# Replacing the row gathers of six 1000-row embedding tables with one-hot matmul lookups, with features reordered and SBUF buffers shared

A Trainium2 kernel in raw Bass, reviewed for correctness before it was run.

## The reference

~~~python
import numpy as np
import jax
import jax.numpy as jnp
def _softmax(x, axis=-1):
    return jax.nn.softmax(x, axis=axis)
def _gelu(x):
    return jax.nn.gelu(x, approximate=True)
def _silu(x):
    return jax.nn.silu(x)
def _sigmoid(x):
    return jax.nn.sigmoid(x)
def _layernorm(x, axis=-1, eps=1e-05):
    m = jnp.mean(x, axis=axis, keepdims=True)
    v = jnp.var(x, axis=axis, keepdims=True)
    return (x - m) / jnp.sqrt(v + eps)
def _scatter_add(tgt, idx, src, axis=0):
    return tgt.at[idx].add(src)
def _segment_sum(src, seg, n):
    return jax.ops.segment_sum(src, seg, n)
kernel_name = 'mk_dlrm_tower_d1_rec_r8_0fd68d'
def setup_inputs(seed: int=0):
    np.random.seed(seed)
    _w = jnp.asarray
    def _rec_inputs():
        import jax
        import jax.numpy as jnp
        _tk = jax.random.key(seed)
        dense_ctx = jax.random.normal(jax.random.fold_in(_tk, 190), (512, 16), jnp.float32)
        ids = jnp.stack([jax.random.randint(jax.random.fold_in(_tk, 200 + f), (512,), 0, v, jnp.int32) for f, v in enumerate([1000, 1000, 1000, 12500, 125000, 12500, 12500, 1250, 12500, 12500, 12500, 12500, 12500, 12500, 125000, 1000, 1000, 12500, 1250, 12500, 1250, 12500, 12500, 1250, 12500, 1000, 1000, 1000, 1000, 1000, 12500, 12500])], axis=1)
        tbl_0 = 0.05 * jax.random.normal(jax.random.fold_in(_tk, 500 + 0), (1000, 64), jnp.float32)
        tbl_1 = 0.05 * jax.random.normal(jax.random.fold_in(_tk, 500 + 1), (1000, 64), jnp.float32)
        tbl_2 = 0.05 * jax.random.normal(jax.random.fold_in(_tk, 500 + 2), (1000, 64), jnp.float32)
        tbl_3 = 0.05 * jax.random.normal(jax.random.fold_in(_tk, 500 + 3), (12500, 64), jnp.float32)
        tbl_4 = 0.05 * jax.random.normal(jax.random.fold_in(_tk, 500 + 4), (125000, 64), jnp.float32)
        tbl_5 = 0.05 * jax.random.normal(jax.random.fold_in(_tk, 500 + 5), (12500, 64), jnp.float32)
        tbl_6 = 0.05 * jax.random.normal(jax.random.fold_in(_tk, 500 + 6), (12500, 64), jnp.float32)
        tbl_7 = 0.05 * jax.random.normal(jax.random.fold_in(_tk, 500 + 7), (1250, 64), jnp.float32)
        tbl_8 = 0.05 * jax.random.normal(jax.random.fold_in(_tk, 500 + 8), (12500, 64), jnp.float32)
        tbl_9 = 0.05 * jax.random.normal(jax.random.fold_in(_tk, 500 + 9), (12500, 64), jnp.float32)
        tbl_10 = 0.05 * jax.random.normal(jax.random.fold_in(_tk, 500 + 10), (12500, 64), jnp.float32)
        tbl_11 = 0.05 * jax.random.normal(jax.random.fold_in(_tk, 500 + 11), (12500, 64), jnp.float32)
        tbl_12 = 0.05 * jax.random.normal(jax.random.fold_in(_tk, 500 + 12), (12500, 64), jnp.float32)
        tbl_13 = 0.05 * jax.random.normal(jax.random.fold_in(_tk, 500 + 13), (12500, 64), jnp.float32)
        tbl_14 = 0.05 * jax.random.normal(jax.random.fold_in(_tk, 500 + 14), (125000, 64), jnp.float32)
        tbl_15 = 0.05 * jax.random.normal(jax.random.fold_in(_tk, 500 + 15), (1000, 64), jnp.float32)
        tbl_16 = 0.05 * jax.random.normal(jax.random.fold_in(_tk, 500 + 16), (1000, 64), jnp.float32)
        tbl_17 = 0.05 * jax.random.normal(jax.random.fold_in(_tk, 500 + 17), (12500, 64), jnp.float32)
        tbl_18 = 0.05 * jax.random.normal(jax.random.fold_in(_tk, 500 + 18), (1250, 64), jnp.float32)
        tbl_19 = 0.05 * jax.random.normal(jax.random.fold_in(_tk, 500 + 19), (12500, 64), jnp.float32)
        tbl_20 = 0.05 * jax.random.normal(jax.random.fold_in(_tk, 500 + 20), (1250, 64), jnp.float32)
        tbl_21 = 0.05 * jax.random.normal(jax.random.fold_in(_tk, 500 + 21), (12500, 64), jnp.float32)
        tbl_22 = 0.05 * jax.random.normal(jax.random.fold_in(_tk, 500 + 22), (12500, 64), jnp.float32)
        tbl_23 = 0.05 * jax.random.normal(jax.random.fold_in(_tk, 500 + 23), (1250, 64), jnp.float32)
        tbl_24 = 0.05 * jax.random.normal(jax.random.fold_in(_tk, 500 + 24), (12500, 64), jnp.float32)
        tbl_25 = 0.05 * jax.random.normal(jax.random.fold_in(_tk, 500 + 25), (1000, 64), jnp.float32)
        tbl_26 = 0.05 * jax.random.normal(jax.random.fold_in(_tk, 500 + 26), (1000, 64), jnp.float32)
        tbl_27 = 0.05 * jax.random.normal(jax.random.fold_in(_tk, 500 + 27), (1000, 64), jnp.float32)
        tbl_28 = 0.05 * jax.random.normal(jax.random.fold_in(_tk, 500 + 28), (1000, 64), jnp.float32)
        tbl_29 = 0.05 * jax.random.normal(jax.random.fold_in(_tk, 500 + 29), (1000, 64), jnp.float32)
        tbl_30 = 0.05 * jax.random.normal(jax.random.fold_in(_tk, 500 + 30), (12500, 64), jnp.float32)
        tbl_31 = 0.05 * jax.random.normal(jax.random.fold_in(_tk, 500 + 31), (12500, 64), jnp.float32)
        _rk = jax.random.fold_in(_tk, 7)
        W_top1 = 0.0441942 * jax.random.normal(jax.random.fold_in(_tk, 801), (512, 512), jnp.float32)
        W_top2 = 0.0441942 * jax.random.normal(jax.random.fold_in(_tk, 802), (512, 256), jnp.float32)
        W_top3 = 0.0625 * jax.random.normal(jax.random.fold_in(_tk, 803), (256, 1), jnp.float32)
        b_top1 = jnp.zeros((512,), jnp.float32)
        b_top2 = jnp.zeros((256,), jnp.float32)
        return (dense_ctx, ids, tbl_0, tbl_1, tbl_2, tbl_3, tbl_4, tbl_5, tbl_6, tbl_7, tbl_8, tbl_9, tbl_10, tbl_11, tbl_12, tbl_13, tbl_14, tbl_15, tbl_16, tbl_17, tbl_18, tbl_19, tbl_20, tbl_21, tbl_22, tbl_23, tbl_24, tbl_25, tbl_26, tbl_27, tbl_28, tbl_29, tbl_30, tbl_31, W_top1, b_top1, W_top2, b_top2, W_top3)
    dense_ctx, ids, tbl_0, tbl_1, tbl_2, tbl_3, tbl_4, tbl_5, tbl_6, tbl_7, tbl_8, tbl_9, tbl_10, tbl_11, tbl_12, tbl_13, tbl_14, tbl_15, tbl_16, tbl_17, tbl_18, tbl_19, tbl_20, tbl_21, tbl_22, tbl_23, tbl_24, tbl_25, tbl_26, tbl_27, tbl_28, tbl_29, tbl_30, tbl_31, W_top1, b_top1, W_top2, b_top2, W_top3 = _rec_inputs()
    def _L0_rec_setup():
        import jax, jax.numpy as jnp
        import numpy as np
        B, F, E = (512, 32, 64)
        P = F * (F - 1) // 2
        key = jax.random.key(seed)
        k1, k2 = jax.random.split(key)
        x = jax.random.normal(k1, (B, F, E), dtype=jnp.float32)
        kernel = jax.random.normal(k2, (E, P, E), dtype=jnp.float32) * 0.05
        return {'x': x, 'kernel': kernel}
    _L0_rec_all = _L0_rec_setup()
    _L0_rec_in = {k: v for k, v in _L0_rec_all.items() if k in ('kernel',)}
    del _L0_rec_all
    return {'dense_ctx': dense_ctx, 'ids': ids, 'tbl_0': tbl_0, 'tbl_1': tbl_1, 'tbl_2': tbl_2, 'tbl_3': tbl_3, 'tbl_4': tbl_4, 'tbl_5': tbl_5, 'tbl_6': tbl_6, 'tbl_7': tbl_7, 'tbl_8': tbl_8, 'tbl_9': tbl_9, 'tbl_10': tbl_10, 'tbl_11': tbl_11, 'tbl_12': tbl_12, 'tbl_13': tbl_13, 'tbl_14': tbl_14, 'tbl_15': tbl_15, 'tbl_16': tbl_16, 'tbl_17': tbl_17, 'tbl_18': tbl_18, 'tbl_19': tbl_19, 'tbl_20': tbl_20, 'tbl_21': tbl_21, 'tbl_22': tbl_22, 'tbl_23': tbl_23, 'tbl_24': tbl_24, 'tbl_25': tbl_25, 'tbl_26': tbl_26, 'tbl_27': tbl_27, 'tbl_28': tbl_28, 'tbl_29': tbl_29, 'tbl_30': tbl_30, 'tbl_31': tbl_31, 'W_top1': W_top1, 'b_top1': b_top1, 'W_top2': W_top2, 'b_top2': b_top2, 'W_top3': W_top3, 'L0_rec_kernel': _L0_rec_in['kernel']}
def reference(dense_ctx, ids, tbl_0, tbl_1, tbl_2, tbl_3, tbl_4, tbl_5, tbl_6, tbl_7, tbl_8, tbl_9, tbl_10, tbl_11, tbl_12, tbl_13, tbl_14, tbl_15, tbl_16, tbl_17, tbl_18, tbl_19, tbl_20, tbl_21, tbl_22, tbl_23, tbl_24, tbl_25, tbl_26, tbl_27, tbl_28, tbl_29, tbl_30, tbl_31, W_top1, b_top1, W_top2, b_top2, W_top3, L0_rec_kernel):
    import jax
    import jax.numpy as jnp
    def _L0_rec_ref(x, kernel):
        import jax, jax.numpy as jnp
        import numpy as np
        B, F, E = (512, 32, 64)
        P = F * (F - 1) // 2
        nf = x.shape[1]
        row_idx, col_idx = np.triu_indices(nf, k=1)
        p = x[:, row_idx, :]
        q = x[:, col_idx, :]
        kp = jnp.einsum('bpe,fpe,bpf->bp', p, kernel, q)
        return kp
    e = jnp.stack([tbl_0[ids[:, 0]], tbl_1[ids[:, 1]], tbl_2[ids[:, 2]], tbl_3[ids[:, 3]], tbl_4[ids[:, 4]], tbl_5[ids[:, 5]], tbl_6[ids[:, 6]], tbl_7[ids[:, 7]], tbl_8[ids[:, 8]], tbl_9[ids[:, 9]], tbl_10[ids[:, 10]], tbl_11[ids[:, 11]], tbl_12[ids[:, 12]], tbl_13[ids[:, 13]], tbl_14[ids[:, 14]], tbl_15[ids[:, 15]], tbl_16[ids[:, 16]], tbl_17[ids[:, 17]], tbl_18[ids[:, 18]], tbl_19[ids[:, 19]], tbl_20[ids[:, 20]], tbl_21[ids[:, 21]], tbl_22[ids[:, 22]], tbl_23[ids[:, 23]], tbl_24[ids[:, 24]], tbl_25[ids[:, 25]], tbl_26[ids[:, 26]], tbl_27[ids[:, 27]], tbl_28[ids[:, 28]], tbl_29[ids[:, 29]], tbl_30[ids[:, 30]], tbl_31[ids[:, 31]]], axis=1)
    z = _L0_rec_ref(e, L0_rec_kernel)
    z = z.reshape(z.shape[0], -1)
    h = jnp.concatenate([z, dense_ctx], axis=1)
    h = jnp.maximum(h @ W_top1 + b_top1, 0.0)
    h = jnp.maximum(h @ W_top2 + b_top2, 0.0)
    y = h @ W_top3
    return y
_drawn_inputs = setup_inputs
def setup_inputs(seed=0):
    import zlib
    import numpy as np
    out = dict(_drawn_inputs(seed))
    spreads = {'b_top1': (0.0, 0.1), 'b_top2': (0.0, 0.1)}
    factors = {'tbl_0': 6.746,
     'tbl_1': 5.893,
     'tbl_2': 5.925,
     'tbl_3': 5.853,
     'tbl_4': 5.194,
     'tbl_5': 6.216,
     'tbl_6': 5.859,
     'tbl_7': 5.251,
     'tbl_8': 5.98,
     'tbl_9': 5.444,
     'tbl_10': 5.938,
     'tbl_11': 5.458,
     'tbl_12': 5.264,
     'tbl_13': 5.552,
     'tbl_14': 5.982,
     'tbl_15': 5.631,
     'tbl_16': 5.246,
     'tbl_17': 6.087,
     'tbl_18': 5.357,
     'tbl_19': 5.809,
     'tbl_20': 5.676,
     'tbl_21': 5.964,
     'tbl_22': 6.061,
     'tbl_23': 6.043,
     'tbl_24': 6.093,
     'tbl_25': 5.235,
     'tbl_26': 6.184,
     'tbl_27': 5.743,
     'tbl_28': 6.133,
     'tbl_29': 5.895,
     'tbl_30': 6.028,
     'tbl_31': 6.563}
    for name, (base, spread) in spreads.items():
        noise = np.random.default_rng([zlib.crc32(name.encode()), seed]).standard_normal(out[name].shape)
        drawn = base * np.exp(spread * noise) if base else spread * noise
        out[name] = jnp.asarray(drawn.astype(out[name].dtype))
    for name, factor in factors.items():
        out[name] = (out[name] * factor).astype(out[name].dtype)
    return out
~~~

## The kernel before

This version passed the check below.

~~~python
import concourse.bass as bass
from concourse import mybir
from contextlib import ExitStack
F32 = mybir.dt.float32
F32R = mybir.dt.float32r
I32 = mybir.dt.int32
MULT = mybir.AluOpType.mult
ADD = mybir.AluOpType.add
SUB = mybir.AluOpType.subtract
NOT_EQUAL = mybir.AluOpType.not_equal
COPY = mybir.ActivationFunctionType.Copy
RELU = mybir.ActivationFunctionType.Relu
P = 128
FEATURES, EMB, BATCH = 32, 64, 512
BTILES = BATCH // P
COUPLES = FEATURES // 2
TILES = [(j, m) for j in range(1, FEATURES) for m in range((j + 1) // 2)]
NTILES = len(TILES)
ROUND = 4
ROUNDS = NTILES // ROUND
CHUNK = 16
CHUNKS = NTILES // CHUNK
CHUNK_ROUNDS = CHUNK // ROUND
BLOCK_ROUNDS = P // (2 * ROUND)
BLOCKS = ROUNDS // BLOCK_ROUNDS
STRIP = 32
PAIRS = FEATURES * (FEATURES - 1) // 2
DENSE = 16
H1, H2 = 512, 256
H1T, H2T = H1 // P, H2 // P
X_SLOTS = 3
M_SLOTS = 3
K_SLOTS = 3
PROD_SLOTS = 5
BIL_SLOTS = 3
def first_tile(couple):
    return couple * couple
def couple_round(couple):
    if couple == 0:
        return 0
    start, end = first_tile(couple - 1), first_tile(couple)
    return min(end // ROUND, max(-(-start // ROUND) + 1, (end - 12) // ROUND))
def chunk_round(q):
    return max(0, CHUNK_ROUNDS * q - 5)
def high_round(q):
    return max(0, chunk_round(q) - 3)
def z_row(tile, second):
    r = tile // ROUND
    return r // BLOCK_ROUNDS, STRIP * (tile % ROUND) + 2 * (r % BLOCK_ROUNDS) + second
def build(nc, ids, tables, kpairs, dense_rows, w1, b1, w2, b2, w3, out):
    couples_at, chunks_at, high_at = {}, {}, {}
    for k in range(COUPLES):
        couples_at.setdefault(couple_round(k), []).append(k)
    for q in range(CHUNKS):
        chunks_at.setdefault(chunk_round(q), []).append(q)
        high_at.setdefault(high_round(q), []).append(q)
    ctx = ExitStack()
    with ctx:
        def sb(name, shape, dt=F32):
            return ctx.enter_context(nc.sbuf_tensor(name, shape, dt))
        def sem(name):
            return ctx.enter_context(nc.semaphore(name))
        ids_sb = sb("ids_sb", [P, BTILES, FEATURES], I32)
        x_rows = sb("x_rows", [P, X_SLOTS, BTILES, 2 * EMB])
        ident = sb("ident", [P, P])
        x_t = sb("x_t", [P, COUPLES, BATCH])
        x_split = sb("x_split", [P, 2, 2, BATCH], F32R)
        moving = sb("moving", [P, M_SLOTS, 2, 2, BATCH], F32R)
        k_raw = sb("k_raw", [P, 2, CHUNK // 2 * P])
        k_split = sb("k_split", [P, 2, 2, CHUNK // 2 * P], F32R)
        k_st = sb("k_st", [P, K_SLOTS, CHUNK, P], F32R)
        prod = sb("prod", [P, PROD_SLOTS, 2, BATCH])
        pick = sb("pick", [P, 2 * STRIP - 2])
        z_t = sb("z_t", [P, BLOCKS, BATCH])
        dense_sb = sb("dense_sb", [P, BLOCKS, BATCH])
        w1_sb = sb("w1_sb", [P, BLOCKS, H1])
        b1_sb = sb("b1_sb", [P, H1T])
        w2_sb = sb("w2_sb", [P, H1T, H2])
        b2_sb = sb("b2_sb", [P, H2T])
        w3_sb = sb("w3_sb", [P, H2T])
        h1_t = sb("h1_t", [P, H1T, BATCH])
        h2_t = sb("h2_t", [P, H2T, BATCH])
        y_sb = sb("y_sb", [1, BATCH])
        bil = ctx.enter_context(nc.psum_tensor("bil", [P, BIL_SLOTS, 2, BATCH], F32))
        z_ps = ctx.enter_context(nc.psum_tensor("z_ps", [P, BATCH], F32))
        t_ps = ctx.enter_context(nc.psum_tensor("t_ps", [P, BATCH], F32))
        ids_in = sem("ids_in")
        weights_in = sem("weights_in")
        zeroed = sem("zeroed")
        pick_zeroed = sem("pick_zeroed")
        ident_ready = sem("ident_ready")
        pick_ready = sem("pick_ready")
        gathered = [sem(f"gathered{i}") for i in range(X_SLOTS)]
        transposed = sem("transposed")
        x_high = sem("x_high")
        x_ready = sem("x_ready")
        x_low = sem("x_low")
        moving_ready = sem("moving_ready")
        k_in = [sem(f"k_in{i}") for i in range(2)]
        k_high = sem("k_high")
        k_low = sem("k_low")
        k_placed = [sem(f"k_placed{i}") for i in range(K_SLOTS)]
        bil_done = sem("bil_done")
        prod_done = sem("prod_done")
        summed = sem("summed")
        z_copied = sem("z_copied")
        h1_sum = sem("h1_sum")
        h1_ready = sem("h1_ready")
        h2_sum = sem("h2_sum")
        h2_ready = sem("h2_ready")
        y_sum = sem("y_sum")
        y_ready = sem("y_ready")
        y_out = sem("y_out")
        block = ctx.enter_context(nc.Block())
        @block.gpsimd
        def _(pool):
            pool.wait_ge(zeroed, 1)
            nc.gpsimd.affine_select(out=ident[:, :], in_=ident[:, :], compare_op=NOT_EQUAL, fill=1.0,
                                    base=0, pattern=[[-1, P]], channel_multiplier=1).then_inc(ident_ready, 1)
            pool.wait_ge(ids_in, 16)
            for k in range(COUPLES):
                if k >= X_SLOTS:
                    pool.wait_ge(transposed, k - X_SLOTS + 1)
                for half in range(2):
                    for c in range(BTILES):
                        nc.gpsimd.indirect_dma_start(
                            x_rows[:, k % X_SLOTS, c, half * EMB:(half + 1) * EMB], None, tables[2 * k + half],
                            bass.IndirectOffsetOnAxis(ap=ids_sb[:, c, 2 * k + half:2 * k + half + 1], axis=0),
                        ).then_inc(gathered[k % X_SLOTS], 16)
        @block.sync
        def _(sp):
            sp.dma_start(ids_sb[:, :, :], ids).then_inc(ids_in, 16)
            for q in range(2):
                sp.dma_start(k_raw[:, q, :], kpairs[q, :, :]).then_inc(k_in[q], 16)
            for dst, src in ((dense_sb[:, :, :], dense_rows), (w1_sb[:, :, :], w1),
                             (b1_sb[:, :], b1), (w2_sb[:, :, :], w2), (b2_sb[:, :], b2), (w3_sb[:, :], w3)):
                sp.dma_start(dst, src).then_inc(weights_in, 16)
            half = CHUNK // 2
            for q in range(CHUNKS):
                sp.wait_ge(k_high, q + 1)
                sp.wait_ge(k_low, q + 1)
                if q + 2 < CHUNKS:
                    sp.dma_start(k_raw[:, q % 2, :], kpairs[q + 2, :, :]).then_inc(k_in[q % 2], 16)
                if q >= K_SLOTS:
                    sp.wait_ge(bil_done, (q - K_SLOTS + 1) * CHUNK // 2)
                for tiles in range(2):
                    for part in range(2):
                        sp.dma_start(
                            k_st[part * EMB:(part + 1) * EMB, q % K_SLOTS, tiles * half:(tiles + 1) * half, :].bitcast(F32),
                            k_split[tiles * EMB:(tiles + 1) * EMB, q % 2, part, :].bitcast(F32).rearrange(
                                "p (t n) -> p t n", t=half),
                        ).then_inc(k_placed[q % K_SLOTS], 16)
            sp.wait_ge(y_ready, 1)
            sp.dma_start(out, y_sb[:, :]).then_inc(y_out, 16)
            sp.wait_ge(y_out, 16)
        @block.scalar
        def _(act):
            def split_k(q):
                act.wait_ge(k_in[q % 2], 16 * (q // 2 + 1))
                if q >= 2:
                    act.wait_ge(k_placed[(q - 2) % K_SLOTS], 64 * ((q - 2) // K_SLOTS + 1))
                nc.scalar.activation(k_split[:, q % 2, 0, :], k_raw[:, q % 2, :], COPY).then_inc(k_high, 1)
            def prepare_x(k):
                act.wait_ge(transposed, k + 1)
                s = k % 2
                if k >= 2:
                    act.wait_ge(x_low, k - 1)
                nc.scalar.activation(x_split[:, s, 0, :], t_ps[:, :], COPY).then_inc(x_high, 1)
                if k >= M_SLOTS:
                    act.wait_ge(bil_done, (first_tile(k - M_SLOTS + 1) - 1) // 2 + 1)
                for feature in range(2):
                    rows = slice(feature * EMB, (feature + 1) * EMB)
                    for part in range(2):
                        if part == 0:
                            act.wait_ge(x_high, k + 1)
                        else:
                            act.wait_ge(x_low, k + 1)
                        for copy in range(2):
                            last = nc.scalar.activation(
                                moving[copy * EMB:(copy + 1) * EMB, k % M_SLOTS, feature, part, :],
                                x_split[rows, s, part, :].bitcast(F32), COPY)
                    last.then_inc(moving_ready, 1)
                    if feature == 0:
                        nc.scalar.activation(x_t[:, k, :], t_ps[:, :], COPY).then_inc(x_ready, 1)
            for r in range(ROUNDS):
                for q in high_at.get(r, []):
                    split_k(q)
                for k in couples_at.get(r, []):
                    prepare_x(k)
            act.wait_ge(weights_in, 16 * 6)
            for n in range(H1T):
                act.wait_ge(h1_sum, n + 1)
                nc.scalar.activation(h1_t[:, n, :], bil[:, n // 2, n % 2, :], RELU,
                                     bias=b1_sb[:, n:n + 1]).then_inc(h1_ready, 1)
            for n in range(H2T):
                act.wait_ge(h2_sum, n + 1)
                nc.scalar.activation(h2_t[:, n, :], bil[:, 2, n, :], RELU, bias=b2_sb[:, n:n + 1]).then_inc(h2_ready, 1)
            act.wait_ge(y_sum, 1)
            nc.scalar.activation(y_sb[:, :], t_ps[0:1, :], COPY).then_inc(y_ready, 1)
        @block.vector
        def _(dve):
            nc.vector.memset(ident[:, :], 0.0).then_inc(zeroed, 1)
            nc.vector.memset(pick[:, :], 0.0).then_inc(pick_zeroed, 1)
            dve.wait_ge(pick_zeroed, 1)
            nc.vector.memset(pick[0:EMB, STRIP - 2:STRIP - 1], 1.0)
            nc.vector.memset(pick[EMB:P, STRIP - 1:STRIP], 1.0).then_inc(pick_ready, 1)
            def split_k(q):
                dve.wait_ge(k_high, q + 1)
                nc.vector.tensor_tensor(k_split[:, q % 2, 1, :], k_raw[:, q % 2, :],
                                        k_split[:, q % 2, 0, :].bitcast(F32), SUB).then_inc(k_low, 1)
            def split_x(k):
                s = k % 2
                dve.wait_ge(x_high, k + 1)
                if k >= 2:
                    dve.wait_ge(moving_ready, 2 * (k - 1))
                nc.vector.tensor_tensor(x_split[:, s, 1, :], t_ps[:, :],
                                        x_split[:, s, 0, :].bitcast(F32), SUB).then_inc(x_low, 1)
            starts = {first_tile(m + 1) - 1 for m in range(COUPLES)}
            def multiply(g):
                dve.wait_ge(bil_done, g + 1)
                if g >= PROD_SLOTS:
                    dve.wait_ge(summed, (g - PROD_SLOTS) // 2 + 1)
                if 2 * g in starts or 2 * g + 1 in starts:
                    dve.wait_ge(x_ready, max(TILES[2 * g][1], TILES[2 * g + 1][1]) + 1)
                ma, mb = TILES[2 * g][1], TILES[2 * g + 1][1]
                if mb == ma + 1:
                    nc.vector.tensor_tensor(prod[:, g % PROD_SLOTS, :, :], bil[:, g % BIL_SLOTS, :, :],
                                            x_t[:, ma:ma + 2, :], MULT).then_inc(prod_done, 1)
                else:
                    nc.vector.tensor_tensor(prod[:, g % PROD_SLOTS, 0, :], bil[:, g % BIL_SLOTS, 0, :],
                                            x_t[:, ma, :], MULT)
                    nc.vector.tensor_tensor(prod[:, g % PROD_SLOTS, 1, :], bil[:, g % BIL_SLOTS, 1, :],
                                            x_t[:, mb, :], MULT).then_inc(prod_done, 1)
            def finish_block(g):
                dve.wait_ge(summed, BLOCK_ROUNDS * (g + 1))
                if g == 0:
                    dve.wait_ge(weights_in, 16 * 6)
                nc.vector.tensor_tensor(z_t[:, g, :], z_ps[:, :], dense_sb[:, g, :], ADD).then_inc(z_copied, 1)
            for r in range(ROUNDS):
                for q in chunks_at.get(r, []):
                    split_k(q)
                early = [k for k in couples_at.get(r, []) if first_tile(k) // ROUND <= r]
                for k in early:
                    split_x(k)
                multiply(2 * r)
                if r % BLOCK_ROUNDS == 1 and r > 1:
                    finish_block(r // BLOCK_ROUNDS - 1)
                for k in couples_at.get(r, []):
                    if k not in early:
                        split_x(k)
                multiply(2 * r + 1)
            finish_block(BLOCKS - 1)
        @block.tensor
        def _(pe):
            def transpose(k):
                slot = k % X_SLOTS
                pe.wait_ge(gathered[slot], 16 * 2 * BTILES * (k // X_SLOTS + 1))
                if k >= 1:
                    pe.wait_ge(x_ready, k)
                    pe.wait_ge(x_low, k)
                for c in range(BTILES):
                    last = nc.tensor.transpose(t_ps[:, c * P:(c + 1) * P], x_rows[:, slot, c, :], ident[:, :])
                last.then_inc(transposed, 1)
            def contract(g):
                if g >= BIL_SLOTS:
                    pe.wait_ge(prod_done, g - BIL_SLOTS + 1)
                for t in range(2):
                    tile = 2 * g + t
                    j = TILES[tile][0]
                    for part in range(2):
                        last = nc.tensor.matmul(
                            bil[:, g % BIL_SLOTS, t, :], k_st[:, tile // CHUNK % K_SLOTS, tile % CHUNK, :],
                            moving[:, j // 2 % M_SLOTS, j % 2, part, :], start=(part == 0), stop=(part == 1))
                last.then_inc(bil_done, 1)
            def sum_round(r):
                g, s = r // BLOCK_ROUNDS, r % BLOCK_ROUNDS
                pe.wait_ge(prod_done, 2 * r + 2)
                if s == 0 and g >= 1:
                    pe.wait_ge(z_copied, g)
                for c in range(ROUND):
                    last = nc.tensor.matmul(
                        z_ps[c * STRIP:(c + 1) * STRIP, :],
                        pick[:, STRIP - 2 - 2 * s:2 * STRIP - 2 - 2 * s],
                        prod[:, (2 * r + c // 2) % PROD_SLOTS, c % 2, :],
                        start=(s == 0), stop=(s == BLOCK_ROUNDS - 1), tile_position=(0, c * STRIP))
                last.then_inc(summed, 1)
            pe.wait_ge(ident_ready, 1)
            pe.wait_ge(pick_ready, 1)
            ready = 0
            for r in range(ROUNDS):
                for k in couples_at.get(r, []):
                    transpose(k)
                if r % CHUNK_ROUNDS == 0:
                    q = r // CHUNK_ROUNDS
                    pe.wait_ge(k_placed[q % K_SLOTS], 64 * (q // K_SLOTS + 1))
                for g in (2 * r, 2 * r + 1):
                    need = max(TILES[2 * g][0], TILES[2 * g + 1][0]) + 1
                    if need > ready:
                        pe.wait_ge(moving_ready, need)
                        ready = need
                    contract(g)
                if r >= 1:
                    sum_round(r - 1)
            sum_round(ROUNDS - 1)
            pe.wait_ge(weights_in, 16 * 6)
            pe.wait_ge(z_copied, BLOCKS - 1)
            for n in range(H1T):
                cols = slice(n * P, (n + 1) * P)
                for g in range(BLOCKS - 1):
                    nc.tensor.matmul(bil[:, n // 2, n % 2, :], w1_sb[:, g, cols], z_t[:, g, :],
                                     start=(g == 0), stop=False)
            pe.wait_ge(z_copied, BLOCKS)
            for n in range(H1T):
                nc.tensor.matmul(bil[:, n // 2, n % 2, :], w1_sb[:, BLOCKS - 1, n * P:(n + 1) * P],
                                 z_t[:, BLOCKS - 1, :], start=False, stop=True).then_inc(h1_sum, 1)
            for n in range(H1T):
                pe.wait_ge(h1_ready, n + 1)
                for m in range(H2T):
                    last = nc.tensor.matmul(bil[:, 2, m, :], w2_sb[:, n, m * P:(m + 1) * P], h1_t[:, n, :],
                                            start=(n == 0), stop=(n == H1T - 1))
                    if n == H1T - 1:
                        last.then_inc(h2_sum, 1)
            for m in range(H2T):
                pe.wait_ge(h2_ready, m + 1)
                last = nc.tensor.matmul(t_ps[0:1, :], w3_sb[:, m:m + 1], h2_t[:, m, :],
                                        start=(m == 0), stop=(m == H2T - 1))
            last.then_inc(y_sum, 1)
def kernel(**inputs):
    import numpy as np
    import concourse.bacc as bacc
    from concourse.bass_utils import run_bass_kernel_spmd
    first, second = np.triu_indices(FEATURES, k=1)
    pair_of = {(int(i), int(j)): n for n, (i, j) in enumerate(zip(first, second))}
    order = [pair_of.get((2 * m + h, j), PAIRS) for j, m in TILES for h in range(2)]
    weight = np.asarray(inputs["L0_rec_kernel"])
    padded = np.concatenate([weight, np.zeros((EMB, 1, EMB), weight.dtype)], axis=1)[:, order, :]
    kpairs = padded.reshape(EMB, CHUNKS, 2, CHUNK // 2 * P).transpose(1, 2, 0, 3).reshape(
        CHUNKS, P, CHUNK // 2 * P)
    w1 = np.asarray(inputs["W_top1"])
    row_of = np.full((BLOCKS, P), PAIRS)
    for t, (j, m) in enumerate(TILES):
        for h in range(2):
            row_of[z_row(t, h)] = pair_of.get((2 * m + h, j), PAIRS)
    dense_of = np.full((BLOCKS, P), DENSE)
    paddings = [z_row(t, 1) for t, (j, m) in enumerate(TILES) if 2 * m + 1 == j]
    for d, at in enumerate(paddings):
        row_of[at], dense_of[at] = PAIRS + d, d
    w1_rows = w1[row_of]
    dense = np.asarray(inputs["dense_ctx"]).T
    dense_rows = np.concatenate([dense, np.zeros((1, BATCH), dense.dtype)], axis=0)[dense_of]
    ids = np.asarray(inputs["ids"]).reshape(BTILES, P, FEATURES).transpose(1, 0, 2)
    arrays = {
        "ids": ids,
        **{f"tbl_{n}": np.asarray(inputs[f"tbl_{n}"]) for n in range(FEATURES)},
        "kpairs": kpairs,
        "dense_rows": dense_rows.transpose(1, 0, 2),
        "w1": w1_rows.transpose(1, 0, 2),
        "b1": np.asarray(inputs["b_top1"]).reshape(H1T, P).T,
        "w2": np.asarray(inputs["W_top2"]).reshape(H1T, P, H2).transpose(1, 0, 2),
        "b2": np.asarray(inputs["b_top2"]).reshape(H2T, P).T,
        "w3": np.asarray(inputs["W_top3"]).reshape(H2T, P).T,
    }
    nc = bacc.Bacc("TRN2", target_bir_lowering=False, num_devices=1)
    aps = {}
    for name in list(arrays):
        array = np.ascontiguousarray(arrays.pop(name))
        arrays[name + "_dram"] = array
        aps[name] = nc.dram_tensor(name + "_dram", array.shape, mybir.dt.from_np(array.dtype),
                                   kind="ExternalInput").ap()
    out = nc.dram_tensor("out_dram", (BATCH, 1), F32, kind="ExternalOutput").ap()
    build(nc, aps["ids"], [aps[f"tbl_{n}"] for n in range(FEATURES)], aps["kpairs"], aps["dense_rows"], aps["w1"], aps["b1"], aps["w2"], aps["b2"], aps["w3"], out.rearrange("b o -> o b"))
    result = run_bass_kernel_spmd(nc, [arrays], core_ids=[0])
    return result.results[0]["out_dram"]
~~~

## The change

The kernel aims to take work off the gather queue at the start, where the first couples wait on indirect DMAs. Six features whose tables have 1000 rows are moved to the front of the feature order. Each of these tables is loaded whole, split into a high and a low float32r part, and looked up by eight accumulating matmuls against one-hot tiles that VectorE builds from the broadcast ids. Room comes from staging ids and tables in `z_t`, placing `h1_t` and `h2_t` in `prod`, and cutting `PROD_SLOTS` to 4; the host turns the pair weights whose feature order is reversed.

~~~diff
--- before.py
+++ after.py
@@ -6,15 +6,26 @@
 I32 = mybir.dt.int32
 MULT = mybir.AluOpType.mult
 ADD = mybir.AluOpType.add
 SUB = mybir.AluOpType.subtract
+IS_EQUAL = mybir.AluOpType.is_equal
 NOT_EQUAL = mybir.AluOpType.not_equal
 COPY = mybir.ActivationFunctionType.Copy
 RELU = mybir.ActivationFunctionType.Relu
 P = 128
 FEATURES, EMB, BATCH = 32, 64, 512
 BTILES = BATCH // P
 COUPLES = FEATURES // 2
+TABLE_ROWS = (1000, 1000, 1000, 12500, 125000, 12500, 12500, 1250, 12500, 12500, 12500, 12500, 12500, 12500,
+              125000, 1000, 1000, 12500, 1250, 12500, 1250, 12500, 12500, 1250, 12500, 1000, 1000, 1000, 1000,
+              1000, 12500, 12500)
+HOT = 6
+HOT_ROWS = 1000
+HOT_CHUNKS = 8
+HOT_PARTS = HOT_ROWS // HOT_CHUNKS
+HOT_COUPLES = HOT // 2
+ORDER = [n for n in range(FEATURES) if TABLE_ROWS[n] == HOT_ROWS][:HOT]
+ORDER += [n for n in range(FEATURES) if n not in ORDER]
 TILES = [(j, m) for j in range(1, FEATURES) for m in range((j + 1) // 2)]
 NTILES = len(TILES)
 ROUND = 4
 ROUNDS = NTILES // ROUND
@@ -29,10 +40,11 @@
 H1, H2 = 512, 256
 H1T, H2T = H1 // P, H2 // P
 X_SLOTS = 3
 M_SLOTS = 3
+HOT_SLOTS = 4
 K_SLOTS = 3
-PROD_SLOTS = 5
+PROD_SLOTS = 4
 BIL_SLOTS = 3
 def first_tile(couple):
     return couple * couple
 def couple_round(couple):
@@ -42,13 +54,13 @@
     return min(end // ROUND, max(-(-start // ROUND) + 1, (end - 12) // ROUND))
 def chunk_round(q):
     return max(0, CHUNK_ROUNDS * q - 5)
 def high_round(q):
-    return max(0, chunk_round(q) - 3)
+    return max(q > 1, chunk_round(q) - 3)
 def z_row(tile, second):
     r = tile // ROUND
     return r // BLOCK_ROUNDS, STRIP * (tile % ROUND) + 2 * (r % BLOCK_ROUNDS) + second
-def build(nc, ids, tables, kpairs, dense_rows, w1, b1, w2, b2, w3, out):
+def build(nc, ids, ids_hot, tables, kpairs, dense_rows, w1, b1, w2, b2, w3, out):
     couples_at, chunks_at, high_at = {}, {}, {}
     for k in range(COUPLES):
         couples_at.setdefault(couple_round(k), []).append(k)
     for q in range(CHUNKS):
@@ -61,8 +73,11 @@
         def sem(name):
             return ctx.enter_context(nc.semaphore(name))
         ids_sb = sb("ids_sb", [P, BTILES, FEATURES], I32)
         x_rows = sb("x_rows", [P, X_SLOTS, BTILES, 2 * EMB])
+        hot_row = sb("hot_row", [P, HOT_CHUNKS])
+        hot_table = sb("hot_table", [P, 2, HOT_CHUNKS, 2, EMB], F32R)
+        one_hot = sb("one_hot", [P, HOT_SLOTS, BATCH], F32R)
         ident = sb("ident", [P, P])
         x_t = sb("x_t", [P, COUPLES, BATCH])
         x_split = sb("x_split", [P, 2, 2, BATCH], F32R)
         moving = sb("moving", [P, M_SLOTS, 2, 2, BATCH], F32R)
@@ -77,11 +92,13 @@
         b1_sb = sb("b1_sb", [P, H1T])
         w2_sb = sb("w2_sb", [P, H1T, H2])
         b2_sb = sb("b2_sb", [P, H2T])
         w3_sb = sb("w3_sb", [P, H2T])
-        h1_t = sb("h1_t", [P, H1T, BATCH])
-        h2_t = sb("h2_t", [P, H2T, BATCH])
         y_sb = sb("y_sb", [1, BATCH])
+        hot_ids = z_t[:, 0:2, :].bitcast(I32)
+        hot_raw = z_t[:, 2:4, :].rearrange("p s (c e) -> p s c e", e=EMB)
+        h2_t = prod[:, 0, :, :]
+        h1_t = prod[:, 1:3, :, :].rearrange("p a b n -> p (a b) n")
         bil = ctx.enter_context(nc.psum_tensor("bil", [P, BIL_SLOTS, 2, BATCH], F32))
         z_ps = ctx.enter_context(nc.psum_tensor("z_ps", [P, BATCH], F32))
         t_ps = ctx.enter_context(nc.psum_tensor("t_ps", [P, BATCH], F32))
         ids_in = sem("ids_in")
@@ -90,8 +107,15 @@
         pick_zeroed = sem("pick_zeroed")
         ident_ready = sem("ident_ready")
         pick_ready = sem("pick_ready")
         gathered = [sem(f"gathered{i}") for i in range(X_SLOTS)]
+        rows_numbered = sem("rows_numbered")
+        hot_in = [sem(f"hot_in{i}") for i in range(2)]
+        hot_high = sem("hot_high")
+        hot_low = sem("hot_low")
+        hot_made = sem("hot_made")
+        hot_used = sem("hot_used")
+        hot_added = sem("hot_added")
         transposed = sem("transposed")
         x_high = sem("x_high")
         x_ready = sem("x_ready")
         x_low = sem("x_low")
@@ -116,28 +140,43 @@
         def _(pool):
             pool.wait_ge(zeroed, 1)
             nc.gpsimd.affine_select(out=ident[:, :], in_=ident[:, :], compare_op=NOT_EQUAL, fill=1.0,
                                     base=0, pattern=[[-1, P]], channel_multiplier=1).then_inc(ident_ready, 1)
+            nc.gpsimd.iota(hot_row[0:HOT_PARTS, :], pattern=[[1, HOT_CHUNKS]], base=0,
+                           channel_multiplier=HOT_CHUNKS,
+                           allow_small_or_imprecise_dtypes=True).then_inc(rows_numbered, 1)
             pool.wait_ge(ids_in, 16)
-            for k in range(COUPLES):
-                if k >= X_SLOTS:
-                    pool.wait_ge(transposed, k - X_SLOTS + 1)
+            for k in range(HOT_COUPLES, COUPLES):
+                n = k - HOT_COUPLES
+                if n >= X_SLOTS:
+                    pool.wait_ge(transposed, n - X_SLOTS + 1)
                 for half in range(2):
                     for c in range(BTILES):
                         nc.gpsimd.indirect_dma_start(
-                            x_rows[:, k % X_SLOTS, c, half * EMB:(half + 1) * EMB], None, tables[2 * k + half],
+                            x_rows[:, n % X_SLOTS, c, half * EMB:(half + 1) * EMB], None, tables[2 * k + half],
                             bass.IndirectOffsetOnAxis(ap=ids_sb[:, c, 2 * k + half:2 * k + half + 1], axis=0),
-                        ).then_inc(gathered[k % X_SLOTS], 16)
+                        ).then_inc(gathered[n % X_SLOTS], 16)
         @block.sync
         def _(sp):
             sp.dma_start(ids_sb[:, :, :], ids).then_inc(ids_in, 16)
-            for q in range(2):
-                sp.dma_start(k_raw[:, q, :], kpairs[q, :, :]).then_inc(k_in[q], 16)
+            def load_hot(f):
+                sp.dma_start(hot_ids[0:HOT_PARTS, f % 2, :],
+                             ids_hot[f:f + 1, :].broadcast_to([HOT_PARTS, BATCH])).then_inc(hot_in[f % 2], 16)
+                sp.dma_start(hot_raw[0:HOT_PARTS, f % 2, :, :],
+                             tables[f].rearrange("(p c) e -> p c e", c=HOT_CHUNKS)).then_inc(hot_in[f % 2], 16)
+            load_hot(0)
+            sp.dma_start(k_raw[:, 0, :], kpairs[0, :, :]).then_inc(k_in[0], 16)
+            load_hot(1)
+            sp.dma_start(k_raw[:, 1, :], kpairs[1, :, :]).then_inc(k_in[1], 16)
             for dst, src in ((dense_sb[:, :, :], dense_rows), (w1_sb[:, :, :], w1),
                              (b1_sb[:, :], b1), (w2_sb[:, :, :], w2), (b2_sb[:, :], b2), (w3_sb[:, :], w3)):
                 sp.dma_start(dst, src).then_inc(weights_in, 16)
             half = CHUNK // 2
             for q in range(CHUNKS):
+                for f in range(2 * q + 2, min(2 * q + 4, HOT)):
+                    sp.wait_ge(hot_low, f - 1)
+                    sp.wait_ge(hot_made, HOT_CHUNKS * (f - 1))
+                    load_hot(f)
                 sp.wait_ge(k_high, q + 1)
                 sp.wait_ge(k_low, q + 1)
                 if q + 2 < CHUNKS:
                     sp.dma_start(k_raw[:, q % 2, :], kpairs[q + 2, :, :]).then_inc(k_in[q % 2], 16)
@@ -159,35 +198,63 @@
                 act.wait_ge(k_in[q % 2], 16 * (q // 2 + 1))
                 if q >= 2:
                     act.wait_ge(k_placed[(q - 2) % K_SLOTS], 64 * ((q - 2) // K_SLOTS + 1))
                 nc.scalar.activation(k_split[:, q % 2, 0, :], k_raw[:, q % 2, :], COPY).then_inc(k_high, 1)
-            def prepare_x(k):
-                act.wait_ge(transposed, k + 1)
-                s = k % 2
-                if k >= 2:
-                    act.wait_ge(x_low, k - 1)
-                nc.scalar.activation(x_split[:, s, 0, :], t_ps[:, :], COPY).then_inc(x_high, 1)
+            def split_table(f):
+                act.wait_ge(hot_in[f % 2], 32 * (f // 2 + 1))
+                if f >= 2:
+                    act.wait_ge(hot_used, HOT_CHUNKS * (f - 1))
+                nc.scalar.activation(hot_table[0:HOT_PARTS, f % 2, :, 0, :], hot_raw[0:HOT_PARTS, f % 2, :, :],
+                                     COPY).then_inc(hot_high, 1)
+            def wait_for_slot(k):
                 if k >= M_SLOTS:
                     act.wait_ge(bil_done, (first_tile(k - M_SLOTS + 1) - 1) // 2 + 1)
+                    if k - M_SLOTS < HOT_COUPLES:
+                        act.wait_ge(hot_added, 2 * (k - M_SLOTS + 1))
+            def prepare_hot(f):
+                act.wait_ge(hot_used, HOT_CHUNKS * (f + 1))
+                wait_for_slot(f // 2)
+                for part in range(2):
+                    for copy in range(2):
+                        last = nc.scalar.activation(
+                            moving[copy * EMB:(copy + 1) * EMB, f // 2 % M_SLOTS, f % 2, part, :],
+                            t_ps[part * EMB:(part + 1) * EMB, :], COPY)
+                last.then_inc(moving_ready, 1)
+            def prepare_x(k):
+                n = k - HOT_COUPLES
+                act.wait_ge(transposed, n + 1)
+                s = n % 2
+                if n >= 2:
+                    act.wait_ge(x_low, n - 1)
+                nc.scalar.activation(x_split[:, s, 0, :], t_ps[:, :], COPY).then_inc(x_high, 1)
+                wait_for_slot(k)
                 for feature in range(2):
                     rows = slice(feature * EMB, (feature + 1) * EMB)
                     for part in range(2):
                         if part == 0:
-                            act.wait_ge(x_high, k + 1)
+                            act.wait_ge(x_high, n + 1)
                         else:
-                            act.wait_ge(x_low, k + 1)
+                            act.wait_ge(x_low, n + 1)
                         for copy in range(2):
                             last = nc.scalar.activation(
                                 moving[copy * EMB:(copy + 1) * EMB, k % M_SLOTS, feature, part, :],
                                 x_split[rows, s, part, :].bitcast(F32), COPY)
                     last.then_inc(moving_ready, 1)
                     if feature == 0:
                         nc.scalar.activation(x_t[:, k, :], t_ps[:, :], COPY).then_inc(x_ready, 1)
+            split_table(0)
+            split_table(1)
             for r in range(ROUNDS):
                 for q in high_at.get(r, []):
                     split_k(q)
                 for k in couples_at.get(r, []):
-                    prepare_x(k)
+                    if k >= HOT_COUPLES:
+                        prepare_x(k)
+                        continue
+                    for f in (2 * k, 2 * k + 1):
+                        if f + 2 < HOT:
+                            split_table(f + 2)
+                        prepare_hot(f)
             act.wait_ge(weights_in, 16 * 6)
             for n in range(H1T):
                 act.wait_ge(h1_sum, n + 1)
                 nc.scalar.activation(h1_t[:, n, :], bil[:, n // 2, n % 2, :], RELU,
@@ -207,22 +274,47 @@
             def split_k(q):
                 dve.wait_ge(k_high, q + 1)
                 nc.vector.tensor_tensor(k_split[:, q % 2, 1, :], k_raw[:, q % 2, :],
                                         k_split[:, q % 2, 0, :].bitcast(F32), SUB).then_inc(k_low, 1)
+            def make_hot(f, add):
+                dve.wait_ge(hot_high, f + 1)
+                nc.vector.tensor_tensor(hot_table[0:HOT_PARTS, f % 2, :, 1, :], hot_raw[0:HOT_PARTS, f % 2, :, :],
+                                        hot_table[0:HOT_PARTS, f % 2, :, 0, :].bitcast(F32), SUB).then_inc(hot_low, 1)
+                if f == 0:
+                    dve.wait_ge(rows_numbered, 1)
+                for c in range(HOT_CHUNKS):
+                    if c == HOT_SLOTS and add:
+                        add_hot(f - 1)
+                    made = f * HOT_CHUNKS + c
+                    if made >= HOT_SLOTS:
+                        dve.wait_ge(hot_used, made - HOT_SLOTS + 1)
+                    nc.vector.tensor_scalar(one_hot[0:HOT_PARTS, made % HOT_SLOTS, :], hot_ids[0:HOT_PARTS, f % 2, :],
+                                            hot_row[0:HOT_PARTS, c:c + 1], None, IS_EQUAL).then_inc(hot_made, 1)
+            def add_hot(f):
+                rows = slice(f % 2 * EMB, f % 2 * EMB + EMB)
+                dve.wait_ge(moving_ready, f + 1)
+                nc.vector.tensor_tensor(x_t[rows, f // 2, :], moving[EMB:P, f // 2 % M_SLOTS, f % 2, 0, :].bitcast(F32),
+                                        moving[EMB:P, f // 2 % M_SLOTS, f % 2, 1, :].bitcast(F32),
+                                        ADD).then_inc(hot_added, 1)
             def split_x(k):
-                s = k % 2
-                dve.wait_ge(x_high, k + 1)
-                if k >= 2:
-                    dve.wait_ge(moving_ready, 2 * (k - 1))
+                n = k - HOT_COUPLES
+                s = n % 2
+                dve.wait_ge(x_high, n + 1)
+                if n >= 2:
+                    dve.wait_ge(moving_ready, HOT + 2 * (n - 1))
                 nc.vector.tensor_tensor(x_split[:, s, 1, :], t_ps[:, :],
                                         x_split[:, s, 0, :].bitcast(F32), SUB).then_inc(x_low, 1)
             starts = {first_tile(m + 1) - 1 for m in range(COUPLES)}
             def multiply(g):
                 dve.wait_ge(bil_done, g + 1)
                 if g >= PROD_SLOTS:
                     dve.wait_ge(summed, (g - PROD_SLOTS) // 2 + 1)
                 if 2 * g in starts or 2 * g + 1 in starts:
-                    dve.wait_ge(x_ready, max(TILES[2 * g][1], TILES[2 * g + 1][1]) + 1)
+                    m = max(TILES[2 * g][1], TILES[2 * g + 1][1])
+                    if m < HOT_COUPLES:
+                        dve.wait_ge(hot_added, 2 * m + 2)
+                    else:
+                        dve.wait_ge(x_ready, m - HOT_COUPLES + 1)
                 ma, mb = TILES[2 * g][1], TILES[2 * g + 1][1]
                 if mb == ma + 1:
                     nc.vector.tensor_tensor(prod[:, g % PROD_SLOTS, :, :], bil[:, g % BIL_SLOTS, :, :],
                                             x_t[:, ma:ma + 2, :], MULT).then_inc(prod_done, 1)
@@ -240,25 +332,45 @@
                 for q in chunks_at.get(r, []):
                     split_k(q)
                 early = [k for k in couples_at.get(r, []) if first_tile(k) // ROUND <= r]
                 for k in early:
-                    split_x(k)
+                    if k >= HOT_COUPLES:
+                        split_x(k)
+                hot = [f for k in couples_at.get(r, []) if k < HOT_COUPLES for f in (2 * k, 2 * k + 1)]
+                for n, f in enumerate(hot):
+                    make_hot(f, n > 0)
+                if hot:
+                    add_hot(hot[-1])
                 multiply(2 * r)
                 if r % BLOCK_ROUNDS == 1 and r > 1:
                     finish_block(r // BLOCK_ROUNDS - 1)
                 for k in couples_at.get(r, []):
-                    if k not in early:
+                    if k not in early and k >= HOT_COUPLES:
                         split_x(k)
                 multiply(2 * r + 1)
             finish_block(BLOCKS - 1)
         @block.tensor
         def _(pe):
+            def look_up(f):
+                pe.wait_ge(hot_low, f + 1)
+                if f >= 1:
+                    pe.wait_ge(moving_ready, f)
+                for c in range(HOT_CHUNKS):
+                    made = f * HOT_CHUNKS + c
+                    pe.wait_ge(hot_made, made + 1)
+                    nc.tensor.matmul(
+                        t_ps[:, :], hot_table[0:HOT_PARTS, f % 2, c, :, :].rearrange("p a e -> p (a e)"),
+                        one_hot[0:HOT_PARTS, made % HOT_SLOTS, :], start=(c == 0), stop=(c == HOT_CHUNKS - 1),
+                    ).then_inc(hot_used, 1)
             def transpose(k):
-                slot = k % X_SLOTS
-                pe.wait_ge(gathered[slot], 16 * 2 * BTILES * (k // X_SLOTS + 1))
-                if k >= 1:
-                    pe.wait_ge(x_ready, k)
-                    pe.wait_ge(x_low, k)
+                n = k - HOT_COUPLES
+                slot = n % X_SLOTS
+                pe.wait_ge(gathered[slot], 16 * 2 * BTILES * (n // X_SLOTS + 1))
+                if n == 0:
+                    pe.wait_ge(moving_ready, HOT)
+                else:
+                    pe.wait_ge(x_ready, n)
+                    pe.wait_ge(x_low, n)
                 for c in range(BTILES):
                     last = nc.tensor.transpose(t_ps[:, c * P:(c + 1) * P], x_rows[:, slot, c, :], ident[:, :])
                 last.then_inc(transposed, 1)
             def contract(g):
@@ -288,9 +400,13 @@
             pe.wait_ge(pick_ready, 1)
             ready = 0
             for r in range(ROUNDS):
                 for k in couples_at.get(r, []):
-                    transpose(k)
+                    if k < HOT_COUPLES:
+                        look_up(2 * k)
+                        look_up(2 * k + 1)
+                    else:
+                        transpose(k)
                 if r % CHUNK_ROUNDS == 0:
                     q = r // CHUNK_ROUNDS
                     pe.wait_ge(k_placed[q % K_SLOTS], 64 * (q // K_SLOTS + 1))
                 for g in (2 * r, 2 * r + 1):
@@ -329,29 +445,37 @@
     import numpy as np
     import concourse.bacc as bacc
     from concourse.bass_utils import run_bass_kernel_spmd
     first, second = np.triu_indices(FEATURES, k=1)
-    pair_of = {(int(i), int(j)): n for n, (i, j) in enumerate(zip(first, second))}
-    order = [pair_of.get((2 * m + h, j), PAIRS) for j, m in TILES for h in range(2)]
+    number = {(int(i), int(j)): n for n, (i, j) in enumerate(zip(first, second))}
+    def pair(tile, h):
+        j, m = TILES[tile]
+        if 2 * m + h == j:
+            return PAIRS, False
+        a, b = ORDER[2 * m + h], ORDER[j]
+        return number[min(a, b), max(a, b)], b < a
     weight = np.asarray(inputs["L0_rec_kernel"])
-    padded = np.concatenate([weight, np.zeros((EMB, 1, EMB), weight.dtype)], axis=1)[:, order, :]
+    both = np.concatenate([weight.transpose(1, 0, 2), weight.transpose(1, 2, 0), np.zeros((1, EMB, EMB), weight.dtype)])
+    pairs = [pair(t, h) for t in range(NTILES) for h in range(2)]
+    padded = both[[2 * PAIRS if n == PAIRS else n + PAIRS * turned for n, turned in pairs]].transpose(1, 0, 2)
     kpairs = padded.reshape(EMB, CHUNKS, 2, CHUNK // 2 * P).transpose(1, 2, 0, 3).reshape(
         CHUNKS, P, CHUNK // 2 * P)
     w1 = np.asarray(inputs["W_top1"])
     row_of = np.full((BLOCKS, P), PAIRS)
-    for t, (j, m) in enumerate(TILES):
+    for t in range(NTILES):
         for h in range(2):
-            row_of[z_row(t, h)] = pair_of.get((2 * m + h, j), PAIRS)
+            row_of[z_row(t, h)] = pair(t, h)[0]
     dense_of = np.full((BLOCKS, P), DENSE)
     paddings = [z_row(t, 1) for t, (j, m) in enumerate(TILES) if 2 * m + 1 == j]
     for d, at in enumerate(paddings):
         row_of[at], dense_of[at] = PAIRS + d, d
     w1_rows = w1[row_of]
     dense = np.asarray(inputs["dense_ctx"]).T
     dense_rows = np.concatenate([dense, np.zeros((1, BATCH), dense.dtype)], axis=0)[dense_of]
-    ids = np.asarray(inputs["ids"]).reshape(BTILES, P, FEATURES).transpose(1, 0, 2)
+    ids = np.asarray(inputs["ids"])[:, ORDER]
     arrays = {
-        "ids": ids,
+        "ids": ids.reshape(BTILES, P, FEATURES).transpose(1, 0, 2),
+        "ids_hot": ids[:, :HOT].T,
         **{f"tbl_{n}": np.asarray(inputs[f"tbl_{n}"]) for n in range(FEATURES)},
         "kpairs": kpairs,
         "dense_rows": dense_rows.transpose(1, 0, 2),
         "w1": w1_rows.transpose(1, 0, 2),
@@ -367,7 +491,7 @@
         arrays[name + "_dram"] = array
         aps[name] = nc.dram_tensor(name + "_dram", array.shape, mybir.dt.from_np(array.dtype),
                                    kind="ExternalInput").ap()
     out = nc.dram_tensor("out_dram", (BATCH, 1), F32, kind="ExternalOutput").ap()
-    build(nc, aps["ids"], [aps[f"tbl_{n}"] for n in range(FEATURES)], aps["kpairs"], aps["dense_rows"], aps["w1"], aps["b1"], aps["w2"], aps["b2"], aps["w3"], out.rearrange("b o -> o b"))
+    build(nc, aps["ids"], aps["ids_hot"], [aps[f"tbl_{n}"] for n in ORDER], aps["kpairs"], aps["dense_rows"], aps["w1"], aps["b1"], aps["w2"], aps["b2"], aps["w3"], out.rearrange("b o -> o b"))
     result = run_bass_kernel_spmd(nc, [arrays], core_ids=[0])
     return result.results[0]["out_dram"]
~~~

## The check

The check is the build for the chip, then a run in the instruction-level simulator with its race detector on. The run must end, and the outputs must be finite and agree with the reference within bounds. The ways it can end:

A. it passes
B. a data race: two accesses to the same memory (SBUF, PSUM or DRAM) that nothing orders, a PSUM bank conflict among them
C. a semaphore race: a wait that different increments can meet, or an increment or clear that is not ordered with a wait and can change what the wait sees
D. deadlock or hang: instructions wait on each other for ever, whether the build finds the cycle, the simulator stops, or the run times out
E. NaN or inf turns up in an output or on the way
F. wrong values: finite, but they differ from the reference by more than the check allows
G. a read of memory that was never written or still holds another tile's data, or an access out of bounds
H. the build refuses the kernel: no space, an operand or instruction that the hardware rules do not allow, or a check of the builder such as low-precision accumulation
I. the chip stops the program with an error

## The review, before the run

**Round-0 cycle (deadlock risk).** Couples 0 and 1 fall in round 0 and couple 2 in round 1.
- ACT runs `split_table(f + 2)` before `prepare_hot(f)`. It therefore waits for SP's `load_hot(f+2)`, which waits for `hot_low >= f+1` and `hot_made >= 8(f+1)`.
- For f=0, `make_hot(0)` needs only `hot_high` 1, `rows_numbered` and `hot_used`. `look_up(0)` needs no `moving_ready`. All eight chunks finish, `load_hot(2)` issues, and `moving_ready` reaches 1.
- `make_hot(1)` stops at c=4 in `add_hot(0)`, which needs `moving_ready >= 1`. That depends only on work already finished.
- The same step repeats for f=1, 2 and 3. `load_hot(4)` and `load_hot(5)` sit in SP's q=1 trip, behind chunk 0's placement, whose `k_high` and `k_low` come before any hot work. No cycle closes.

**`PROD_SLOTS` 4.** `multiply(2r)` and `multiply(2r+1)` both need `summed >= r-1`, which is `sum_round(r-2)` at the end of PE round r-1. That needs `prod_done >= 2r-2`, already given. At the block edge, `sum_round(16)` needs `z_copied >= 1`. `finish_block(0)` runs in DVE round 17 and waits only for `summed >= 16` and the six loads counted by `weights_in`. Safe.

**`one_hot`.** DVE waits `hot_used >= made-3` before reusing one of four slots; PE waits `hot_made >= made+1`. Safe.

**`hot_table`.** ACT waits `hot_used >= 8(f-1)`, so `look_up(f-2)` is finished. DVE's low half follows `hot_high`; PE follows `hot_low`. Safe.

**`hot_ids`, `hot_raw` in `z_t`.** A reload waits for both readers: `hot_low` implies ACT's copy through `hot_high`, and `hot_made` covers the compares. `finish_block` first writes `z_t` in round 17, long after round 1. `hot_in` gets 32 per feature against `32 * (f // 2 + 1)`, and feature f+2 loads only after f's total was observed.

**`t_ps`.** `look_up(f)` waits `moving_ready >= f`, and the first transpose waits `moving_ready >= HOT`. After that the shifted `x_ready` and `x_low` counts match n = k-3.

**`moving`.** Hot features add one each, so feature j still means `moving_ready >= j+1`. Feature 0 is read only by `add_hot`, which `bil_done` would miss. `act.wait_ge(hot_added, 2 * (k - M_SLOTS + 1))` covers it when couples 3, 4 and 5 take the slots.

**`x_t`.** First uses at tiles 0, 3 and 8 wait `hot_added` 2, 4 and 6. Tile 15 waits `x_ready >= 1`. Both `add_hot` inputs start at partition 64.

**`h1_t`, `h2_t` in `prod`.** The last pick matmuls lead to `summed` 64, `z_copied` 4, the final W1 matmuls and `h1_sum`, and only then does ACT write. Safe.

**Gather slots.** `n % X_SLOTS`, `transposed` and `gathered` are all shifted by three alike. Ids and tables are both permuted by `ORDER`.

**Layout.** Iota gives 8p+c, which matches `"(p c) e -> p c e"` with 125·8 = 1000. K=125 on both matmul operands; partitions 125–127 are never read. Ids below 1000 are exact in fp32. The stationary columns are high then low, so `t_ps[part * EMB:...]` selects correctly.

**Pair weights.** With b < a the contracted axis must be the reference's e. `weight.transpose(1, 2, 0)` provides that, and `row_of` uses the same pair number. The sixteen padding rows still carry the dense context.

**Numerics.** One-hot products are exact. `x_t` becomes high+low, the same split the contraction already uses.

**Space.** About 185,656 bytes per partition against 185,624 before, under the roughly 208 KiB that the Trainium skill's SBUF page gives as usable. PSUM stays at eight banks.

**`high_round`.** `max(q > 1, ...)` yields False or True as keys, which equal 0 and 1. Only chunk 2 moves, to round 1, still before its low half in round 3.

The least trusted place is the four-engine ring in round 0, followed by builder acceptance of the int32 compare into float32r and the broadcast load.

A 86%, B 4%, C 1%, D 3%, E 0.5%, F 2%, G 0.5%, H 2.5%, I 0.5%

Forecast: A

## The result

The version passed the check.

## An earlier try

An earlier version of this change deadlocked:

~~~text
DeadlockException: Deadlock detected!
simulate(): machine quiescent with 17 timeline(s) still parked — deadlock:
  core 0 I-132: parked on SemWait { wait: SyncWait { sync_type: semaphore, id: 118, ant_name: Some("transposed"), wait_mode: sem_ge_imm, wait_value: Some(1), wait_reg: None }, receive_overhead_ns: 8 }
  core 0 I-1495: parked on SemWait { wait: SyncWait { sync_type: semaphore, id: 122, ant_name: Some("moving_ready"), wait_mode: sem_ge_imm, wait_value: Some(1), wait_reg: None }, receive_overhead_ns: 12 }
  core 0 I-401: parked on SemWait { wait: SyncWait { sync_type: semaphore, id: 114, ant_name: Some("hot_made"), wait_mode: sem_ge_imm, wait_value: Some(16), wait_reg: None }, receive_overhead_ns: 0 }
  core 0 I-548: parked on SemWait { wait: SyncWait { sync_type: semaphore, id: 123, ant_name: Some("k_in0"), wait_mode: sem_ge_imm, wait_value: Some(32), wait_reg: None }, receive_overhead_ns: 4 }
  core 0 I-902: parked on SemWait { wait: SyncWait { sync_type: semaphore, id: 115, ant_name: Some("hot_used"), wait_mode: sem_ge_imm, wait_value: Some(9), wait_reg: None }, receive_overhead_ns: 7 }
[cut]
~~~

From that version to this one:

~~~diff
--- before.py
+++ after.py
@@ -55,7 +55,7 @@
 def chunk_round(q):
     return max(0, CHUNK_ROUNDS * q - 5)
 def high_round(q):
-    return max(0, chunk_round(q) - 3)
+    return max(q > 1, chunk_round(q) - 3)
 def z_row(tile, second):
     r = tile // ROUND
     return r // BLOCK_ROUNDS, STRIP * (tile % ROUND) + 2 * (r % BLOCK_ROUNDS) + second
@@ -114,7 +114,6 @@
         hot_low = sem("hot_low")
         hot_made = sem("hot_made")
         hot_used = sem("hot_used")
-        hot_moved = sem("hot_moved")
         hot_added = sem("hot_added")
         transposed = sem("transposed")
         x_high = sem("x_high")
@@ -209,6 +208,8 @@
             def wait_for_slot(k):
                 if k >= M_SLOTS:
                     act.wait_ge(bil_done, (first_tile(k - M_SLOTS + 1) - 1) // 2 + 1)
+                    if k - M_SLOTS < HOT_COUPLES:
+                        act.wait_ge(hot_added, 2 * (k - M_SLOTS + 1))
             def prepare_hot(f):
                 act.wait_ge(hot_used, HOT_CHUNKS * (f + 1))
                 wait_for_slot(f // 2)
@@ -217,7 +218,7 @@
                         last = nc.scalar.activation(
                             moving[copy * EMB:(copy + 1) * EMB, f // 2 % M_SLOTS, f % 2, part, :],
                             t_ps[part * EMB:(part + 1) * EMB, :], COPY)
-                    last.then_inc(hot_moved if part == 0 else moving_ready, 1)
+                last.then_inc(moving_ready, 1)
             def prepare_x(k):
                 n = k - HOT_COUPLES
                 act.wait_ge(transposed, n + 1)
@@ -274,13 +275,15 @@
                 dve.wait_ge(k_high, q + 1)
                 nc.vector.tensor_tensor(k_split[:, q % 2, 1, :], k_raw[:, q % 2, :],
                                         k_split[:, q % 2, 0, :].bitcast(F32), SUB).then_inc(k_low, 1)
-            def make_hot(f):
+            def make_hot(f, add):
                 dve.wait_ge(hot_high, f + 1)
                 nc.vector.tensor_tensor(hot_table[0:HOT_PARTS, f % 2, :, 1, :], hot_raw[0:HOT_PARTS, f % 2, :, :],
                                         hot_table[0:HOT_PARTS, f % 2, :, 0, :].bitcast(F32), SUB).then_inc(hot_low, 1)
                 if f == 0:
                     dve.wait_ge(rows_numbered, 1)
                 for c in range(HOT_CHUNKS):
+                    if c == HOT_SLOTS and add:
+                        add_hot(f - 1)
                     made = f * HOT_CHUNKS + c
                     if made >= HOT_SLOTS:
                         dve.wait_ge(hot_used, made - HOT_SLOTS + 1)
@@ -288,9 +291,9 @@
                                             hot_row[0:HOT_PARTS, c:c + 1], None, IS_EQUAL).then_inc(hot_made, 1)
             def add_hot(f):
                 rows = slice(f % 2 * EMB, f % 2 * EMB + EMB)
-                dve.wait_ge(hot_moved, f + 1)
-                nc.vector.tensor_tensor(x_t[rows, f // 2, :], t_ps[EMB:P, :],
-                                        moving[EMB:P, f // 2 % M_SLOTS, f % 2, 0, :].bitcast(F32),
+                dve.wait_ge(moving_ready, f + 1)
+                nc.vector.tensor_tensor(x_t[rows, f // 2, :], moving[EMB:P, f // 2 % M_SLOTS, f % 2, 0, :].bitcast(F32),
+                                        moving[EMB:P, f // 2 % M_SLOTS, f % 2, 1, :].bitcast(F32),
                                         ADD).then_inc(hot_added, 1)
             def split_x(k):
                 n = k - HOT_COUPLES
@@ -334,9 +337,7 @@
                         split_x(k)
                 hot = [f for k in couples_at.get(r, []) if k < HOT_COUPLES for f in (2 * k, 2 * k + 1)]
                 for n, f in enumerate(hot):
-                    make_hot(f)
-                    if n:
-                        add_hot(f - 1)
+                    make_hot(f, n > 0)
                 if hot:
                     add_hot(hot[-1])
                 multiply(2 * r)
@@ -353,7 +354,6 @@
                 pe.wait_ge(hot_low, f + 1)
                 if f >= 1:
                     pe.wait_ge(moving_ready, f)
-                    pe.wait_ge(hot_added, f)
                 for c in range(HOT_CHUNKS):
                     made = f * HOT_CHUNKS + c
                     pe.wait_ge(hot_made, made + 1)
@@ -367,7 +367,6 @@
                 pe.wait_ge(gathered[slot], 16 * 2 * BTILES * (n // X_SLOTS + 1))
                 if n == 0:
                     pe.wait_ge(moving_ready, HOT)
-                    pe.wait_ge(hot_added, HOT)
                 else:
                     pe.wait_ge(x_ready, n)
                     pe.wait_ge(x_low, n)
~~~

## Why

**The round-0 ring decides the result.** In the earlier try, `high_round(2)` was `max(0, chunk_round(2) - 3)`. `chunk_round(2)` is 3, so ACT ran `split_k(2)` in round 0, ahead of `prepare_hot(0)`. The five printed waits, each placed by its semaphore and value, form this picture:

- ACT stands at `k_in0` 32 in `split_k(2)`. In code order, `prepare_hot(0)` comes after that wait.
- SP stands at `hot_made` 16, which is `load_hot(3)` in trip q=0. In code order, the load of `kpairs[2]`, which would raise `k_in0` to 32, comes after it.
- DVE stands at `hot_used` 9, which is `made` = 12, chunk 4 of feature 1. The compares that would bring `hot_made` to 16 come at and after that point.
- PE stands at `moving_ready` 1 in `look_up(1)`. The ninth `hot_used` increment comes after that wait.

So ACT waits for SP, SP for DVE, DVE for PE, and PE for ACT's `prepare_hot(0)`. The Pool wait on `transposed` 1 is a consequence of the ring.

`max(q > 1, ...)` breaks it by moving `split_k(2)` to round 1. By then SP's trip q=0 needs only counts reached in round 0: `hot_low` 2, `hot_made` 16, `k_high` 1 and `k_low` 1.

**A second cycle lay behind the first.** In the earlier code `add_hot(0)` followed the whole of `make_hot(1)`. DVE would wait for `hot_used` 9 inside `make_hot(1)`, while PE's `look_up(1)` also had `pe.wait_ge(hot_added, f)` ahead of its first matmul. PE waits for `add_hot(0)`, and DVE would reach it only after PE's ninth matmul. This follows from the code; the log shows PE one wait earlier.

The present version removes the PE wait. It also calls `add_hot(f - 1)` at `if c == HOT_SLOTS and add:`, where its only need is `moving_ready >= f`, already on its way from ACT.

**`t_ps`.** `add_hot` now reads both halves from `moving`, so ACT is the only reader of a hot lookup. `pe.wait_ge(moving_ready, f)` therefore waits for the last reader before the bank is overwritten. In the earlier code `hot_moved` let DVE read `t_ps[EMB:P, :]` while ACT copied the same partitions as part 1. The PSUM page of the Trainium skill counts two engines reading one bank and quadrant at the same time as a collision. That overlap was not run.

**`moving`.** With the PE waits on `hot_added` gone, `wait_for_slot` carries `act.wait_ge(hot_added, 2 * (k - M_SLOTS + 1))`. `bil_done` counts no read of feature 0, because no tile has j = 0, and for the other hot features it counts PE's reads but not `add_hot`'s.

**`one_hot` and `hot_table`.** DVE waits `hot_used >= made - HOT_SLOTS + 1` before reusing a slot. ACT waits `HOT_CHUNKS * (f - 1)` before refilling a table half.

**`prod` with four slots.** `multiply(2r)` and `multiply(2r+1)` need `summed` r-1, given by `sum_round(r-2)` in PE round r-1. That in turn needs `prod_done` 2r-2.

**Values.** Iota's 8p+c matches `"(p c) e -> p c e"`. Pairs whose order is reversed use `weight.transpose(1, 2, 0)`, and `row_of` uses the same pair number.

**Not settled.** The two deadlock repairs came together, so no run shows either alone. The earlier try had no `hot_added` wait in `wait_for_slot`, but it stopped before any `moving` slot was reused, so no run shows what that wait does; other paths may also order that reuse. Twelve of the 17 parked timelines are not printed.

## On a chip

The pass shows that the modelled semaphores, races and values hold; agreement with silicon, float32r rounding of the high and low parts included, is not run. By the DMA page of the Trainium skill, HWDGE takes the largest number up to 16 that divides the slowest dimension of both sides, so the 125-partition loads of `hot_ids` and `hot_raw` would use at most 5 DMA engines; this concerns speed and was not timed.

## The review in hindsight

The forecast was right. The deciding step was the trace of round 0: "`make_hot(1)` stops at c=4 in `add_hot(0)`, which needs `moving_ready >= 1`. That depends only on work already finished." It follows all four engines with real counts through the place where the earlier try stuck. The review also saw that `bil_done` would miss feature 0, which is the reason given above for the `hot_added` wait.

One gap matters. On `high_round` the review says "Only chunk 2 moves, to round 1, still before its low half in round 3." That is true, but it checks the move only against the later consumer. The move is one of the edges that keep the ring open: with `split_k(2)` left in round 0, ACT waits for `kpairs[2]` before `prepare_hot(0)`, while SP holds that load behind `load_hot(3)`. Asking what ACT runs next after `split_k(2)`, and what SP runs just before the load, would have shown why the line changed.

Its remark that chunk 0's `k_high` and `k_low` come before any hot work leaves out `split_table(0)` and `split_table(1)`, which ACT runs before `split_k(0)` and which need only the first loads. The trace also stops at features 0 to 3, apart from the loads of features 4 and 5. Round 1, where `split_k(2)` now precedes `prepare_hot(4)`, is not worked out. `split_k(2)` does not stall there, because `load_hot(3)`, the load of `kpairs[2]` and chunk 0's placement need only round-0 counts.

## What to carry to other kernels

When new staged work is put into in-order engine streams, list for each engine every wait that stands ahead of the new work, older prefetch steps included, and follow the ring through all engines with real counts. Where a producer has fewer slots than one trip fills, anything the consumer needs from that same producer before it frees a slot must stand before the point where the slots run out. When a wait is removed to break a cycle, find which buffer it also protected and state that order elsewhere.
